# A change to a kernel

A Trainium2 kernel in raw Bass. Each change is traced through the code before it is run; then its result is given, and at the end why.

## The inputs

From the reference program:

~~~python
kernel_name = 'mk_conv_preact_d2_conv_nchw128_fa776f'
_drawn_inputs = setup_inputs
def setup_inputs(seed: int = 0):
    np.random.seed(seed)
    _w = jnp.asarray
    def _rec_inputs():
        import jax
        import jax.numpy as jnp
        _gk = jax.random.key(seed)
        x = -0.0003929 + 0.9999 * jax.random.normal(jax.random.fold_in(_gk, 1), (8, 128, 128, 128), jnp.float32)
        return x
    x = _rec_inputs()
    def _L0_conv_setup():
        import jax, jax.numpy as jnp
        import numpy as np
        HEADS = 4
        DIM_HEAD = 32
        DIM = 128
        HIDDEN = HEADS * DIM_HEAD
        key = jax.random.key(seed)
        k1, k2, k3, k4 = jax.random.split(key, 4)
        B, C, H, W = (8, DIM, 128, 128)
        x = jax.random.normal(k1, (B, C, H, W), dtype=jnp.float32)
        w_qkv = jax.random.normal(k2, (3 * HIDDEN, DIM), dtype=jnp.float32) * (1.0 / np.sqrt(DIM))
        w_out = jax.random.normal(k3, (DIM, HIDDEN), dtype=jnp.float32) * (1.0 / np.sqrt(HIDDEN))
        b_out = jax.random.normal(k4, (DIM,), dtype=jnp.float32) * 0.01
        return {'x': x, 'w_qkv': w_qkv, 'w_out': w_out, 'b_out': b_out}
    _L0_conv_all = _L0_conv_setup()
    _L0_conv_in = {k: v for k, v in _L0_conv_all.items() if k in ('w_qkv', 'w_out', 'b_out', )}
    del _L0_conv_all
    def _L1_conv_setup():
        import jax, jax.numpy as jnp
        import numpy as np
        K = 3
        OUT = 128
        PAD = K // 2
        key = jax.random.key(seed)
        k1, k2 = jax.random.split(key)
        x = jax.random.normal(k1, (32, 128, 56, 56), dtype=jnp.float32)
        weight = jax.random.normal(k2, (K * K * OUT, 128), dtype=jnp.float32) * 0.05
        return {'x': x, 'weight': weight}
    _L1_conv_all = _L1_conv_setup()
    _L1_conv_in = {k: v for k, v in _L1_conv_all.items() if k in ('weight', )}
    del _L1_conv_all
    return {
        "x": x,
        "L0_conv_w_qkv": _L0_conv_in["w_qkv"],
        "L0_conv_w_out": _L0_conv_in["w_out"],
        "L0_conv_b_out": _L0_conv_in["b_out"],
        "L1_conv_weight": _L1_conv_in["weight"],
    }
def setup_inputs(seed=0):
    import zlib
    import numpy as np
    out = dict(_drawn_inputs(seed))
    spreads = {}
    factors = {'L0_conv_b_out': 6.295}
    for name, (base, spread) in spreads.items():
        noise = np.random.default_rng([zlib.crc32(name.encode()), seed]).standard_normal(out[name].shape)
        drawn = base * np.exp(spread * noise) if base else spread * noise
        out[name] = jnp.asarray(drawn.astype(out[name].dtype))
    for name, factor in factors.items():
        out[name] = (out[name] * factor).astype(out[name].dtype)
    return out
~~~

## The kernel

This version passes the check below. Parts that the changes do not touch are left out, as marked.

~~~python
from contextlib import ExitStack
import numpy as np
import concourse.bass as bass
import concourse.mybir as mybir
IMAGES, CH, HEIGHT, WIDTH = 8, 128, 128, 128
PIXELS = HEIGHT * WIDTH
GROUPS = 32
HEADS = 4
KSIZE = 3
EPS = 1e-5
HUGE = 3.0e38
HALF = 512
BLOCK = 2 * HALF
BLOCKS = PIXELS // BLOCK
# ... lines 15 to 18 left out
RING = 4
FIRST_PLACES = tuple([("ring", n) for n in range(4)] + [("points", n) for n in range(3)] + [("tiles", n) for n in range(4)]
                     + [("pair", n) for n in range(2)] + [("e_block", n) for n in range(2)] + [("et", 0)])
TILE_ROWS = 16
TILES = HEIGHT // TILE_ROWS
ALL_TILES = IMAGES * TILES
QUADS = TILE_ROWS // 4
UNITS = 6
PAIRS = UNITS // 2
CONV_BANKS = 3
PADDED = WIDTH + 2
# ... lines 30 to 35 stand in the diff
FAR = 1.0 / (2.0 * P2 * (P2 - 1.0))
NEAR = 1.0 / (2.0 * (1.0 - P2))
TAPS = ((FAR, P1 * FAR, P2 * FAR), (FAR, -P1 * FAR, P2 * FAR), (NEAR, NEAR, NEAR), (NEAR, -NEAR, NEAR),
        (1.0 / P2, 0.0, 0.0), (0.0, 0.0, 1.0))
WITH_CENTRE = 4
MOMENT_GROUPS = tuple((b, b + 1) for b in range(0, BLOCKS, 2))
HEAD_BLOCKS = 8
FIRST_GROUPS = (tuple(range(HEAD_BLOCKS)),) + MOMENT_GROUPS[HEAD_BLOCKS // 2:]
def groups_of(q):
    return MOMENT_GROUPS if q else FIRST_GROUPS
def groups_until(q):
    return sum(len(groups_of(i)) for i in range(q))
# ... lines 48 to 53 left out
def unit_events(k):
    t, i = divmod(k, UNITS)
    ahead = t + 1 < ALL_TILES
    first, last = t % TILES == 0, t % TILES == TILES - 1
    out = [("unit", k)]
    split_last = not native_pair(t, 2)
    if i == 0:
        out += [("high", t, 2)] if t and split_last else []
        out += [] if first else [("edge", t - 1)]
        out += [("differences", t + 1)] if ahead else []
    elif i == 1:
        out += [("take_far", t)]
        out += [] if first else [("send", t - 1)]
        out += [("low", t, 2)] if t and split_last else []
        out += [("far", t + 1)] if ahead else []
    elif i == 2:
        out += [("far_sums", t)]
        out += [("high", t + 1, 0)] if ahead and not native_pair(t + 1, 0) else []
        out += [("weighted", t + 1)] if ahead else []
    elif i == 3:
        out += [("take_near", t)] + ([("far_rows", t)] if t < ALL_TILES - 1 else [])
        out += [("low", t + 1, 0)] if ahead and not native_pair(t + 1, 0) else []
        out += [("near", t + 1)] if ahead else []
    elif i == 4:
        out += [("near_sums", t)]
        out += [("row_end", t)] if first else []
        out += [("high", t + 1, 1), ("outer", t + 1)] if ahead else []
    else:
        out += [("origin", t)]
        if t == ALL_TILES - 1:
            out += [("first_rows", t), ("row_end", t), ("edge", t), ("last_row", t)]
        elif last:
            out += [("row_end", t), ("edge", t), ("send", t)]
        out += [("low", t + 1, 1), ("ends", t + 1), ("load_tile", t + 3)] if ahead else []
    return out
FIRST_TILE = {(0, 6): [("differences", 0)], (0, 7): [("outer", 0)], (0, 12): [("far", 0)], (0, 13): [("weighted", 0)],
              (0, 14): [("near", 0)], (0, 15): [("ends", 0), ("load_tile", 2)],
              (1, 0): [("high", 0, 0), ("low", 0, 0)], (1, 1): [("high", 0, 1), ("low", 0, 1)],
              (1, 2): [("high", 0, 2), ("low", 0, 2)]}
FIRST_STATS = (2, 2, 1, 2, 1, 2, 1, 2, 1, 1, 1, 0, 0, 0, 0, 0)
def moment_events(q, b):
    if b == 0:
# ... lines 96 to 102 stand in the diff
        out += [("weights_high", p, u), ("weights_low", p, u)]
    return out
def stat_events(q, b):
    i, at = (q + 1, (b + 4,)) if b < 12 else (q + 2, (b - 12,))
    if q == 1 and b < 4:
        at = (2 * b, 2 * b + 1)
    return [event for j in at for event in (("stat", i, j), ("load_stat", BLOCKS * (i - 1) + j + 2))] if i < IMAGES else []
def first_step_events():
    out = [("load_tile", 0), ("load_tile", 1)]
    pending = iter(range(BLOCKS))
    for b in range(BLOCKS):
        out += {12: [("mean", 1), ("deviation", 1)], 13: [("variance", 1), ("eps", 1)]}.get(b, [])
        out += [("key", b + 1), ("turn", b, 0)] if b else [("turn", b, 0), ("key", b + 1)]
        out += [("max", b + 1), ("evict", b, 0), ("exp", b + 1)]
        out += [("gram", b - 1), ("add_gram", b - 1)] if b else [("add_cov", 0, 0)]
        out += [("scale_key", 1)] if b == 14 else []
        out += [("moments", 1)] if b == 11 else []
# ... lines 120 to 133 stand in the diff
    out = []
    p = q - 1
    def chain(n):
# ... lines 137 to 143 stand in the diff
            if n == 7:
                beside.insert(beside.index(("outer", beside[0][1] // UNITS + 1)), ("root", p))
            out.extend(beside)
        out += compose_events(p, (0, 1, 2)) + compose_events(p, (3, 4, 5))
        for k in units:
            out.extend(unit_events(k))
        return out
    if q == 0:
        return first_step_events()
    for b in range(BLOCKS):
        s = BLOCKS * q + b
        first_unit = UNITS_PER_BLOCK * (s - BLOCKS - LAG)
        chained, composes = b < LAG, b == LAG
        def work(n):
            out.extend(unit_events(first_unit + n) if first_unit >= 0 else [])
        out += [("turn", s, 0)]
        if composes:
            out.extend(compose_events(p, (0, 1, 2)))
        out += [("key", s + 1)] if s + 1 < ALL_BLOCKS else []
        out += [("evict", s, 0)]
        out += [("key_high", s + 2)] if s + 2 < ALL_BLOCKS else []
        if chained:
            chain(3 * b)
        if q + 1 < IMAGES:
# ... lines 168 to 181 stand in the diff
        out += [("scale_key", q + 1)] if q + 1 < IMAGES and b == 14 else []
        out += [("evict", s, 1)]
        if composes:
            work(0)
        work(1)
        out += [("gram", s)]
        out += [("key_low", s + 2)] if s + 2 < ALL_BLOCKS else []
        out += [("exp", s + 1)] if s + 1 < ALL_BLOCKS else []
# ... lines 190 to 199 stand in the diff
def build(nc, x, w_key, w_value, w_query, w_out, b_out, w_top, w_middle, w_bottom, identity, group_mean, head_mask, out):
    f32, f32r = mybir.dt.float32, mybir.dt.float32r
    ALU, ACT = mybir.AluOpType, mybir.ActivationFunctionType
    ctx = ExitStack()
    with ctx:
        def sb(name, shape, dt=f32):
            return ctx.enter_context(nc.sbuf_tensor(name, shape, dt))
        def ps(name, shape):
            return ctx.enter_context(nc.psum_tensor(name, shape, f32))
        def sem(name):
            return ctx.enter_context(nc.semaphore(name))
        x_ring = sb("x_ring", [CH, RING, BLOCK])
# ... lines 212 to 237 left out
        cov = sb("cov", [CH, 2 * CH])
# ... lines 239 to 249 left out
        mask = sb("mask", [CH, CH])
        chain_sb = sb("chain_sb", [CH, CH])
        a_full = sb("a_full", [CH, CH])
        a_rows = sb("a_rows", [CH, CH])
        a_dev = sb("a_dev", [CH, CH])
        second = sb("second", [CH, CH])
        form = sb("form", [CH, CH])
        moments = sb("moments", [CH, 2])
        means = sb("means", [CH, 2, 2])
        rstd = sb("rstd", [CH, 2])
        b_mean = sb("b_mean", [CH, 2])
# ... lines 261 to 266 stand in the diff
        neg_pivot = sb("neg_pivot", [CH, 1])
        dev = sb("dev", [CH, 1])
        var_in = sb("var_in", [CH, 1])
        var_eps = sb("var_eps", [CH, 1])
        b_sb = sb("b_sb", [CH, 1])
        x1_offset = sb("x1_offset", [CH, 1])
        x1_means = sb("x1_means", [CH, 1])
        x1_twice = sb("x1_twice", [CH, 1])
        x1_both = sb("x1_both", [CH, 1])
        x1_bias = sb("x1_bias", [CH, 1])
        x1_group = sb("x1_group", [CH, 1])
# ... lines 278 to 299 left out
        constants_set = sem("constants_set")
        first_loaded = [sem(f"first_loaded{n}") for n in range(BLOCKS - RING)]
        ring_loaded = [sem(f"ring_loaded{n}") for n in range(RING)]
        pair_loaded = [sem(f"pair_loaded{n}") for n in range(2)]
        tile_loaded = [sem(f"tile_loaded{n}") for n in range(2)]
        head_turned = sem("head_turned")
        head_moved = sem("head_moved")
        head_summed = sem("head_summed")
        weights_step = sem("weights_step")
        first_stats = sem("first_stats")
        pivot_added = sem("pivot_added")
# ... lines 311 to 316 stand in the diff
        mean_done = sem("mean_done")
        dev_ready = sem("dev_ready")
        var_in_ready = sem("var_in_ready")
        var_done = sem("var_done")
        var_eps_ready = sem("var_eps_ready")
        rstd_ready = sem("rstd_ready")
        wk_now_ready = sem("wk_now_ready")
        wk_hi_ready = sem("wk_hi_ready")
        wk_ready = sem("wk_ready")
        key_hi_ready = sem("key_hi_ready")
        key_lo_ready = sem("key_lo_ready")
# ... lines 328 to 389 left out
        def moments_before(q, b):
            return groups_until(q) + sum(1 for group in groups_of(q) if group[-1] < max(b, HEAD_BLOCKS if q == 0 else 0))
# ... lines 392 to 422 left out
        def first_signal(n):
            kind, m = FIRST_PLACES[n]
            return ring_loaded[m] if kind == "ring" else first_loaded[n - RING], 16
# ... lines 426 to 430 left out
        def _(sp):
            def load_block(s):
                q, b = divmod(s, BLOCKS)
                sp.dma_start(x_ring[:, s % RING, :], x[q, :, b * BLOCK:(b + 1) * BLOCK]).then_inc(ring_loaded[s % RING], 16)
# ... lines 435 to 450 left out
            for n, src in enumerate((w_top, w_middle, w_bottom)):
# ... lines 452 to 459 left out
            for q in range(IMAGES + 1):
                for what, *at in step_events(q):
                    if what == "load":
                        if at[0] < ALL_BLOCKS:
                            sp.wait_ge(xt_done, 2 * (at[0] - RING) + 2)
                            load_block(at[0])
                    elif what == "load_stat":
                        if at[0] < BLOCKS * (IMAGES - 1):
                            sp.wait_ge(stat_done[at[0] % 2], at[0] // 2)
                            load_pair(at[0])
                    elif what == "load_tile":
# ... lines 471 to 475 left out
                    elif what in ("first_rows", "last_row"):
                        made = slice(0, 3) if what == "first_rows" else slice(3, 4)
                        sp.wait_ge(last_rows_made, 1 if what == "first_rows" else 2)
                        sp.dma_start(rows_of(out, at[0]).rearrange("c (t r w) -> c t r w", r=4, w=WIDTH)[:, :, made],
                                     stage[:, at[0] % 2, :, made]).then_inc(last_stored, 16)
                    elif what == "far_rows":
# ... lines 482 to 488 left out
        def _(pe):
# ... lines 490 to 531 left out
                    if native:
                        last = pe.matmul(rows(conv_ps[:, k % CONV_BANKS, :]), native_weights(i)[:, w],
                                         native_window(t, i)[:, :, dx:dx + WIDTH], start=(c == 0), stop=(c == KSIZE - 1))
                        continue
                    last = three(rows(conv_ps[:, k % CONV_BANKS, :]), wc_hi[:, i, w], wc_lo[:, i, w],
                                 win_hi[:, i, :, dx:dx + WIDTH], win_lo[:, i, :, dx:dx + WIDTH], c == 0, c == KSIZE - 1)
                last.then_inc(unit_done, 1)
            def key(s):
                if s % BLOCKS == 0:
                    pe.wait_ge(wk_ready, s // BLOCKS + 1)
# ... lines 542 to 552 stand in the diff
                last.then_inc(key_done, 1)
            def turn(s, h):
                n = 2 * s + h
                if n:
                    pe.wait_ge(xt_ready, n)
                for i in range(SUB):
                    last = pe.transpose(xt_ps[:, i * 128:(i + 1) * 128],
                                        x_ring[:, s % RING, h * HALF + i * 128:h * HALF + (i + 1) * 128], ident[:, :])
                last.then_inc(xt_done, 1)
                pe.wait_ge(exp_ready, s + 1)
                if n:
# ... lines 564 to 588 left out
            def moment_product(q, n):
                group = groups_of(q)[n]
                last_block = BLOCKS * q + group[-1]
                follower = group[-1] + 1
# ... lines 593 to 601 left out
                for b in group:
                    s = BLOCKS * q + b
                    pe.wait_ge(part_low_ready, splits(s))
                    for i in range(2 * SUB):
                        start, stop = b == group[0] and i == 0, b == group[-1] and i == 2 * SUB - 1
# ... lines 607 to 611 left out
            def chain(p, n):
# ... lines 613 to 634 left out
                elif n == 6:
                    pe.wait_ge(second_ready, p + 1)
                    last = pe.matmul(mat_ps, a_full[:, :], second[:, :], start=True, stop=True)
                elif n == 7:
                    last = column(VAR1, gmat[:, :], square_mean[:, :])
                else:
                    for g, u in enumerate((2, 4, 5)):
# ... lines 642 to 646 left out
            def step(q):
                for what, *at in step_events(q):
                    if what == "unit":
                        unit(at[0])
                    elif what == "key":
                        key(at[0])
                    elif what == "turn":
                        turn(*at)
                    elif what == "gram":
                        gram_product(at[0])
                    elif what == "cov":
                        moment_product(*at)
                    elif what == "chain":
                        chain(*at)
                    elif what == "compose":
                        compose(*at)
                    elif what == "mean":
                        pe.wait_ge(moments_ready, at[0] + 1)
                        pe.wait_ge(gram_added, BLOCKS * (at[0] - 1) + (11 if at[0] == 1 else 13))
                        pe.wait_ge(cov_added, moments_before(at[0] - 1, 10 if at[0] == 1 else 12))
                        column(MEAN, gmat[:, :], moments[:, 0:1]).then_inc(mean_done, 1)
                    elif what == "variance":
# ... lines 669 to 695 left out
            pe.wait_ge(moments_ready, 1)
            column(MEAN, gmat[:, :], moments[:, 0:1]).then_inc(mean_done, 1)
# ... lines 698 to 703 left out
        def _(act):
# ... lines 705 to 734 left out
                act.wait_ge(et_done, n + 1)
                act.activation(et[:, s % 2, h, :, :], et_ps.rearrange("n (s c) -> n s c", c=CH), ACT.Identity).then_inc(et_ready, 1)
            def part_high(s):
                act.wait_ge(xt_ready, 2 * s + 2)
                q, b = divmod(s, BLOCKS)
                act.wait_ge(cov_done, groups_until(q) + sum(1 for group in groups_of(q) if group[0] <= b - 2))
                act.activation(x_parts[:, s % 2, :, 0, :], xt[:, s % 2, :, 1:GRAM], ACT.Identity).then_inc(part_high_ready, 1)
            def key_high(s):
                act.wait_ge(ring_loaded[s % RING], 16 * (s // RING + 1))
                act.wait_ge(key_done, s)
# ... lines 745 to 756 stand in the diff
                if t:
                    act.wait_ge(unit_done, UNITS * (t - 1) + 2 * pair + 2)
                act.wait_ge(points_ready, PAIRS * t + pair + 1)
                act.activation(inner(pair_of(win_hi, pair)), pair_of(points, pair), ACT.Identity).then_inc(win_hi_ready, 1)
            def with_edges(dst, src, table):
                act.activation(dst[:, :, 1:WIDTH - 1], src[:, :, 1:WIDTH - 1], ACT.Identity, bias=table[:, 0:1])
                act.activation(dst[:, :, 0:1], src[:, :, 0:1], ACT.Identity, bias=table[:, 1:2])
                return act.activation(dst[:, :, WIDTH - 1:WIDTH], src[:, :, WIDTH - 1:WIDTH], ACT.Identity, bias=table[:, 2:3])
            def take_far(t):
                act.wait_ge(unit_done, UNITS * t + 1)
# ... lines 767 to 780 left out
                act.wait_ge(unit_done, UNITS * t + (5 if r == 0 else 6))
                at = conv_ps[:, 1, 0:WIDTH] if r == 0 else conv_ps[:, 2, (QUADS - 1) * WIDTH:QUADS * WIDTH]
                with_edges(rows(at), rows(at), edges[:, p % 2, 1 if r == 0 else 2, :]).then_inc(row_fixed, 1)
            def step(q):
                for what, *at in step_events(q):
                    if what == "exp":
                        exp_block(at[0])
                    elif what == "evict":
                        evict(*at)
                    elif what == "key_high":
                        key_high(at[0])
# ... lines 792 to 798 stand in the diff
                    elif what == "weights_high":
                        p, u = at
                        act.wait_ge(composed, UNITS * p + u + 1)
                        made = wc_hi[:, u, :]
                        if p + 1 == IMAGES and u in NATIVE_UNITS:
                            made = native_weights(u)
                        act.activation(made, conv_ps[:, u % CONV_BANKS, 0:KSIZE * CH], ACT.Identity).then_inc(weights_high, 1)
                    elif what == "take_far":
                        take_far(at[0])
                    elif what == "take_near":
                        take_near(at[0])
                    elif what == "far_rows":
                        act.wait_ge(far_summed, at[0] + 1)
                        act.activation(far_sum[:, :, 2:4], far_sum[:, :, 0:2], ACT.Identity, scale=P2).then_inc(far_rows_made, 1)
                    elif what == "row_end":
# ... lines 814 to 818 left out
        def _(dve):
            def then(signal, value, instruction):
                instruction.then_inc(signal, 1)
                dve.wait_ge(signal, value)
            def prepare_weights(part):
                g0, g1, g2 = (taps_of(n) for n in range(KSIZE))
                far, far_more, near, near_more, odd, last = (base[:, n, :] for n in range(UNITS))
                if part == 0:
                    dve.wait_ge(conv_weights_loaded, 16 * 3)
                    dve.tensor_tensor(near, g0, g2, ALU.add)
                    dve.scalar_tensor_tensor(out=far, in0=g2, scalar=P2, in1=g0, op0=ALU.mult, op1=ALU.add)
                    then(weights_step, 1, dve.tensor_scalar(odd, g1, P1, None, ALU.mult))
                elif part == 1:
                    dve.tensor_tensor(far_more, far, odd, ALU.subtract)
                    dve.tensor_tensor(near_more, near, g1, ALU.subtract)
                    then(weights_step, 2, dve.tensor_copy(last, g2))
                    dve.tensor_tensor(far, far, odd, ALU.add)
                    then(weights_step, 3, dve.tensor_tensor(near, near, g1, ALU.add))
                elif part == 2:
                    dve.tensor_scalar(far, far, FAR, None, ALU.mult)
                    dve.tensor_scalar(far_more, far_more, FAR, None, ALU.mult)
                    dve.tensor_scalar(near, near, NEAR, None, ALU.mult)
                elif part == 3:
                    dve.tensor_scalar(near_more, near_more, NEAR, None, ALU.mult)
                    then(weights_step, 4, dve.tensor_scalar(odd, g0, 1.0 / P2, None, ALU.mult))
                else:
                    for u in range(WITH_CENTRE):
                        done = dve.tensor_scalar(tap_ident[:, u, :], ident[:, :], TAPS[u][1], None, ALU.mult)
                    then(weights_step, 5, done)
# ... lines 848 to 861 stand in the diff
                            dve.wait_ge(stat_done[n], BLOCKS // 2)
                    then(moments_ready, i + 1, dve.bn_aggr(moments[:, :], x_stats[:, :]))
# ... lines 864 to 871 stand in the diff
            def take_deviation(i):
                dve.wait_ge(mean_done, i + 1)
                group = vec_ps[:, MEAN:MEAN + 1]
                dve.tensor_copy(means[:, i % 2, 0:1], group)
                dve.tensor_copy(means[:, i % 2, 1:2], moments[:, 0:1])
                dve.tensor_tensor(b_mean[:, i % 2:i % 2 + 1], b_sb[:, :], group, ALU.add)
                then(dev_ready, i + 1, dve.tensor_tensor(dev[:, :], moments[:, 0:1], group, ALU.subtract))
                dve.scalar_tensor_tensor(out=var_in[:, :], in0=dev[:, :], scalar=dev[:, 0:1], in1=moments[:, 1:2],
                                         op0=ALU.mult, op1=ALU.add if i < 2 else ALU.subtract).then_inc(var_in_ready, 1)
            def take_eps(i):
                dve.wait_ge(var_done, i + 1)
                dve.tensor_scalar(var_eps[:, :], vec_ps[:, VAR:VAR + 1], EPS, None, ALU.add).then_inc(var_eps_ready, 1)
            def scale_key(i):
# ... lines 885 to 887 left out
                then(wk_now_ready, i + 1, dve.tensor_scalar(wk_now[:, :], wk_raw[:, :], rstd[:, i % 2:i % 2 + 1], -1.0,
                                                            ALU.mult, ALU.mult))
                then(wk_hi_ready, i + 1, dve.tensor_copy(wk_hi[:, :], wk_now[:, :]))
                dve.tensor_tensor(wk_lo[:, :], wk_now[:, :], wk_hi[:, :].bitcast(f32), ALU.subtract).then_inc(wk_ready, 1)
            def running_max(s):
# ... lines 893 to 897 left out
                dve.tensor_scalar(e_block[:, s % 2, :], key_ps, 1.0, neg_max[:, before:before + 1],
                                  ALU.mult, ALU.min, accum_out=neg_max[:, b % 4:b % 4 + 1]).then_inc(max_ready, 1)
            def add_gram(s):
                q, b = divmod(s, BLOCKS)
                dve.wait_ge(gram_done, s + 1)
                if b == 0:
                    dve.tensor_copy(gram[:, :], gram_ps[:, 0:GRAM]).then_inc(gram_added, 1)
                    return
                dve.wait_ge(alpha_ready, (BLOCKS - 1) * q + b)
                dve.wait_ge(gram_added, s)
                dve.scalar_tensor_tensor(out=gram[:, :], in0=gram[:, :], scalar=alpha[:, b % 4:b % 4 + 1],
                                         in1=gram_ps[:, 0:GRAM], op0=ALU.mult, op1=ALU.add).then_inc(gram_added, 1)
            def part_low(s):
                dve.wait_ge(part_high_ready, splits(s))
# ... lines 912 to 918 stand in the diff
                dve.wait_ge(cov_done, groups_until(q) + n + 1)
                if q == 0 and n == 0:
                    dve.tensor_copy(cov[:, 0:CH], head_cov_ps).then_inc(cov_added, 1)
                    return
                if n == 0:
                    dve.tensor_copy(cov[:, :], cov_ps).then_inc(cov_added, 1)
                    return
                dve.wait_ge(cov_added, groups_until(q) + n)
                if q == 0 and n == 1:
                    dve.tensor_tensor(cov[:, 0:CH], cov[:, 0:CH], cov_ps[:, 0:CH], ALU.add)
                    dve.tensor_copy(cov[:, CH:2 * CH], cov_ps[:, CH:2 * CH]).then_inc(cov_added, 1)
                    return
                dve.tensor_tensor(cov[:, :], cov[:, :], cov_ps, ALU.add).then_inc(cov_added, 1)
            def take_second(p):
                dve.wait_ge(cov_added, groups_until(p + 1))
                then(second_ready, p + 1, dve.scalar_tensor_tensor(out=second[:, :], in0=cov[:, CH:2 * CH], scalar=2.0, in1=cov[:, 0:CH],
                                                                   op0=ALU.mult, op1=ALU.add))
            def fold(p, n):
# ... lines 937 to 942 left out
                if n == 0:
                    dve.wait_ge(gram_added, BLOCKS * (p + 1))
                    then(denom_ready, p + 1, dve.reciprocal(denom_inv[:, :], gram[:, 0:1]))
                    dve.tensor_scalar(gram[:, 1:GRAM], gram[:, 1:GRAM], denom_inv[:, 0:1], None, ALU.mult).then_inc(chain_in, 1)
                elif n == 1:
                    dve.tensor_scalar(chain_sb[:, :], mat_ps, mean, scale, ALU.subtract, ALU.mult).then_inc(chain_in, 1)
                elif n == 2:
                    dve.tensor_tensor(chain_sb[:, :], mat_ps, mask[:, :], ALU.mult).then_inc(chain_in, 1)
                elif n == 3:
                    dve.tensor_copy(chain_sb[:, :], mat_ps).then_inc(chain_in, 1)
                elif n == 4:
                    dve.scalar_tensor_tensor(out=a_full[:, :], in0=mat_ps, scalar=scale, in1=ident[:, :],
                                             op0=ALU.mult, op1=ALU.add).then_inc(chain_in, 1)
                elif n == 5:
                    of_group, of_means = vec_ps[:, MEANS:MEANS + 1], vec_ps[:, MEANS + 1:MEANS + 2]
                    then(offset_ready, p + 1, dve.tensor_tensor(x1_offset[:, :], b_mean[:, now:now + 1], of_group, ALU.subtract))
                    dve.scalar_tensor_tensor(out=x1_twice[:, :], in0=of_means, scalar=2.0, in1=x1_offset[:, :],
                                             op0=ALU.mult, op1=ALU.add)
                    dve.tensor_tensor(x1_means[:, :], x1_offset[:, :], of_means, ALU.add)
                    dve.tensor_copy(a_rows[:, :], mat_ps).then_inc(chain_in, 1)
                elif n == 6:
                    group = vec_ps[:, GROUP:GROUP + 1]
                    dve.tensor_copy(x1_group[:, :], group)
                    dve.tensor_tensor(x1_bias[:, :], x1_offset[:, :], group, ALU.subtract)
                    dve.tensor_tensor(x1_both[:, :], x1_twice[:, :], group, ALU.subtract).then_inc(chain_in, 1)
                elif n == 7:
                    then(form_ready, p + 1, dve.scalar_tensor_tensor(out=form[:, :], in0=mat_ps, scalar=1.0 / PIXELS,
                                                                     in1=a_rows[:, :], op0=ALU.mult, op1=ALU.mult))
                    then(form_summed, p + 1, dve.reduce_sum(form_sum[:, :], form[:, :], axis=mybir.AxisListType.X))
                    dve.scalar_tensor_tensor(out=square_mean[:, :], in0=x1_both[:, :], scalar=x1_bias[:, 0:1],
                                             in1=form_sum[:, :], op0=ALU.mult, op1=ALU.add).then_inc(chain_in, 1)
                elif n == 8:
                    dve.tensor_scalar(var1_eps[:, :], vec_ps[:, VAR1:VAR1 + 1], EPS, None, ALU.add).then_inc(var1_ready, 1)
                else:
                    table = edges[:, now, :, :]
                    sums = vec_ps[:, TAP_SUMS:TAP_SUMS + 9].rearrange("c (g k) -> c g k", k=3)
                    then(tap_sums_ready, p + 1, dve.tensor_tensor(tap_sums[:, :, :], sums, tap_factor[:, :, :], ALU.mult))
                    dve.tensor_tensor(table[:, :, 1:2], tap_sums[:, :, 1:2], tap_sums[:, :, 2:3], ALU.add)
                    then(sides_ready, p + 1, dve.tensor_tensor(table[:, :, 2:3], tap_sums[:, :, 0:1], tap_sums[:, :, 2:3], ALU.add))
                    then(middles_ready, p + 1, dve.tensor_tensor(table[:, :, 0:1], table[:, :, 1:2], tap_sums[:, :, 0:1], ALU.add))
                    dve.tensor_scalar(table[:, 0, :], table[:, 0, :], x1_group[:, 0:1], None, ALU.add).then_inc(edges_ready, 1)
            def root(p):
                dve.wait_ge(rstd1_ready, p + 1)
                then(std1_ready, p + 1, dve.tensor_tensor(std1[:, :], var1_eps[:, :], rstd1[:, :], ALU.mult))
                dve.tensor_tensor(offset_dev[:, :], x1_bias[:, :], rstd1[:, :], ALU.mult)
                dve.tensor_scalar(a_dev[:, :], a_rows[:, :], rstd1[:, 0:1], None, ALU.mult)
                dve.scalar_tensor_tensor(out=wc_made[:, :, :], in0=tap_ident[:, :, :], scalar=std1[:, 0:1],
                                         in1=base[:, 0:WITH_CENTRE, CENTRE], op0=ALU.mult, op1=ALU.add).then_inc(chain_in, 1)
            def differences(t):
# ... lines 992 to 995 left out
                dve.tensor_tensor(diffs[:, 1:3], lower[:, 0:2], lower[:, 2:4], ALU.subtract).then_inc(differences_ready, 1)
            def outer(t):
# ... lines 998 to 1002 left out
                dve.tensor_tensor(diffs[:, 0:4:3], above[:, 0:4:3], below[:, 0:4:3], ALU.subtract).then_inc(outer_ready, 1)
# ... lines 1004 to 1006 left out
            def far(t):
# ... lines 1008 to 1012 left out
                dve.scalar_tensor_tensor(out=made[0], in0=diffs[:, 1], scalar=-P1, in1=diffs[:, 2],
                                         op0=ALU.mult, op1=ALU.subtract)
                dve.scalar_tensor_tensor(out=made[1], in0=diffs[:, 1], scalar=P1, in1=diffs[:, 2],
                                         op0=ALU.mult, op1=ALU.subtract).then_inc(points_ready, 1)
            def weigh(t):
                lower = x_tile[:, t % 2, 1:1 + TILE_ROWS, :].rearrange("c (t r) w -> c t r w", r=4)
                dve.scalar_tensor_tensor(out=weighted[:, :, :, :], in0=lower[:, :, 0:2], scalar=-P2, in1=lower[:, :, 2:4],
                                         op0=ALU.mult, op1=ALU.add).then_inc(weighted_ready, 1)
            def near(t):
                dve.wait_ge(weighted_ready, t + 1)
                dve.tensor_tensor(points[:, 2], weighted[:, :, 1], weighted[:, :, 0], ALU.add)
                dve.tensor_tensor(points[:, 3], weighted[:, :, 1], weighted[:, :, 0], ALU.subtract).then_inc(points_ready, 1)
            def ends(t):
# ... lines 1026 to 1030 left out
                dve.scalar_tensor_tensor(out=made, in0=diffs[:, 0:2], scalar=P2, in1=diffs[:, 2:4],
                                         op0=ALU.mult, op1=ALU.subtract).then_inc(points_ready, 1)
            def low(t, pair):
                dve.wait_ge(win_hi_ready, windows_split(t, pair))
                dve.tensor_tensor(inner(pair_of(win_lo, pair)), pair_of(points, pair),
                                  inner(pair_of(win_hi, pair)).bitcast(f32), ALU.subtract).then_inc(win_lo_ready, 1)
            def far_sums(t):
# ... lines 1038 to 1042 left out
                dve.tensor_tensor(far_sum[:, :, 0], rows(far_sb[:, :]), product, ALU.add)
                dve.scalar_tensor_tensor(out=far_sum[:, :, 1], in0=product, scalar=-P1, in1=rows(far2_sb[:, :]),
                                         op0=ALU.mult, op1=ALU.add).then_inc(far_summed, 1)
            def near_sums(t):
# ... lines 1047 to 1051 left out
                dve.tensor_tensor(stage[:, t % 2, :, 2], rows(near_sb[:, :]), product, ALU.add)
                dve.tensor_tensor(stage[:, t % 2, :, 1], rows(near_sb[:, :]), product, ALU.subtract).then_inc(near_summed, 1)
            def origin(t):
# ... lines 1055 to 1058 left out
                dve.tensor_tensor(stage[:, t % 2, :, 0], stage[:, t % 2, :, 2], rows(conv_ps[:, 1, :]),
                                  ALU.add).then_inc(origin_added, 1)
            def edge(t):
# ... lines 1062 to 1067 left out
                dve.tensor_tensor(stage[:, t % 2, :, 3], stage[:, t % 2, :, 1], rows(conv_ps[:, 2, :]),
                                  ALU.add).then_inc(edge_added, 1)
            def first_rows(t):
                dve.wait_ge(far_summed, t + 1)
                dve.wait_ge(origin_added, t + 1)
                dve.tensor_tensor(stage[:, t % 2, :, 0:2], stage[:, t % 2, :, 0:2], far_sum[:, :, 0:2], ALU.add)
                dve.scalar_tensor_tensor(out=stage[:, t % 2, :, 2], in0=far_sum[:, :, 0], scalar=P2,
                                         in1=stage[:, t % 2, :, 2], op0=ALU.mult, op1=ALU.add).then_inc(last_rows_made, 1)
            def last_row(t):
                dve.wait_ge(edge_added, t + 1)
                dve.scalar_tensor_tensor(out=stage[:, t % 2, :, 3], in0=far_sum[:, :, 1], scalar=P2 - 1.0,
                                         in1=stage[:, t % 2, :, 3], op0=ALU.mult, op1=ALU.add).then_inc(last_rows_made, 1)
            def step(q):
                tile_work = {"differences": differences, "outer": outer, "far": far, "weighted": weigh, "near": near, "ends": ends, "low": low,
                             "far_sums": far_sums, "near_sums": near_sums, "origin": origin, "edge": edge,
                             "first_rows": first_rows, "last_row": last_row, "fold": fold, "root": root, "max": running_max, "add_gram": add_gram,
                             "add_cov": add_moments, "split_low": part_low, "key_low": key_low, "second": take_second, "pivot": pivot, "moments": take_moments,
                             "deviation": take_deviation, "eps": take_eps, "scale_key": scale_key, "prepare": prepare_weights}
                for what, *at in step_events(q):
# ... lines 1087 to 1093 stand in the diff
                        if p + 1 == IMAGES and u in NATIVE_UNITS:
                            continue
                        dve.wait_ge(weights_high, UNITS * p + u + 1)
                        dve.tensor_tensor(wc_lo[:, u, :], conv_ps[:, u % CONV_BANKS, 0:KSIZE * CH],
                                          wc_hi[:, u, :].bitcast(f32), ALU.subtract).then_inc(weights_low, 1)
            for n in range(BLOCKS):
                signal, value = first_signal(n)
                dve.wait_ge(signal, value)
                for h in range(2):
                    j = 2 * n + h
                    ins = dve.bn_stats(x_stats[:, 6 * j:6 * j + 6], first_place(n)[:, h * HALF:(h + 1) * HALF])
# ... lines 1105 to 1117 left out
        def _(pool):
# ... lines 1119 to 1125 left out
            for g, factor in enumerate((1.0 / NEAR, -P2, -1.0)):
# ... lines 1127 to 1132 left out
            for q in range(IMAGES + 1):
                for what, *at in step_events(q):
                    if what == "root":
                        pool.wait_ge(var1_ready, at[0] + 1)
                        pool.tensor_tensor(rstd1[:, :], var1_eps[:, :], minus_half[:, :], ALU.pow).then_inc(rstd1_ready, 1)
                    elif what == "eps":
                        root_of(at[0])
                    elif what == "send":
# ... lines 1141 to 1144 left out
                        pool.dma_start(rows_of(out, t), stage[:, t % 2].rearrange("c t r w -> c (t r w)"),
                                       accum_op=ALU.add).then_inc(stage_added[t % 2], 16)
_ORDER = ["x", "w_key", "w_value", "w_query", "w_out", "b_out", "w_top", "w_middle", "w_bottom", "identity", "group_mean", "head_mask"]
def kernel(x, L0_conv_w_qkv, L0_conv_w_out, L0_conv_b_out, L1_conv_weight):
# ... lines 1149 to 1156 left out
    arrays = {
        "x": x.reshape(IMAGES, CH, PIXELS),
# ... lines 1159 to 1169 left out
    args = [nc.dram_tensor(f"in_{n}", arrays[n].shape, mybir.dt.float32, kind="ExternalInput").ap() for n in _ORDER]
    args.append(nc.dram_tensor("out", (IMAGES, CH, PIXELS), mybir.dt.float32, kind="ExternalOutput").ap())
# ... lines 1172 to 1174 left out
~~~

## The check

Each version is built for the chip and then run in the instruction-level simulator with its race detector on. The run must end, and the outputs must be finite and agree with the reference within bounds. A version can fail by a data race, a semaphore race, a deadlock, NaN or inf, wrong values, a read of memory that it has not written, or a refusal by the build. The simulator fills memory that was never written with NaN and refuses most reads of bytes that still belong to an earlier tile.

## Change 1, to the kernel above

~~~diff
--- before.py
+++ after.py
@@ -30,6 +30,7 @@
 COLUMNS = (0, 2, 1)
 CENTRE = slice((KSIZE - 1) * CH, KSIZE * CH)
 CHAIN = 9
+FIRST_PARTED = BLOCKS + 2
 UNITS_PER_BLOCK = 3
 LAG = 3
 P1, P2 = 2.0, 4.0
@@ -96,7 +97,7 @@
         q, b = q - 1, BLOCKS
     if q < 0 or (q == 0 and b == HEAD_BLOCKS):
         return []
-    return [(what, q, n) for n, group in enumerate(groups_of(q)) if group[-1] == b - 1 for what in ("cov", "add_cov")]
+    return [(q, n) for n, group in enumerate(groups_of(q)) if group[-1] == b - 1]
 def compose_events(p, units):
     out = [("compose", p, u) for u in units]
     for u in units:
@@ -120,14 +121,14 @@
         out += [("split_low", b - 1)] if b > HEAD_BLOCKS else []
         out += [("turn", b, 1), ("evict", b, 1)]
         out += [] if b < HEAD_BLOCKS else [("split_high", b)]
-        out += moment_events(0, b) if b else []
+        for at in moment_events(0, b) if b else []:
+            out += [("cov", *at), ("add_cov", *at)]
         out += [("prepare", b - 1)] if 1 <= b < 6 else []
         out.append(("load", b + RING))
         for _ in range(FIRST_STATS[b]):
             j = next(pending)
             out += [("stat", 1, j), ("load_stat", j + 2)]
         out += FIRST_TILE.get((0, b), [])
-        out += [("key_high", BLOCKS), ("key_low", BLOCKS)] if b == 14 else [("key_high", BLOCKS + 1), ("key_low", BLOCKS + 1)] if b == 15 else []
     out += [("gram", BLOCKS - 1), ("add_gram", BLOCKS - 1), ("split_low", BLOCKS - 1), ("fold", 0, 0), ("pivot", 2)]
     return out
 def step_events(q):
@@ -137,7 +138,8 @@
         out.extend([("chain", p, n), ("fold", p, n + 1)])
     if q == IMAGES:
         units = iter(range(UNITS_PER_BLOCK * (q * BLOCKS - BLOCKS - LAG), UNITS * ALL_TILES))
-        out += moment_events(q, 0) + [("second", p)]
+        for at in moment_events(q, 0):
+            out += [("cov", *at), ("add_cov", *at), ("second", p)]
         for n in range(CHAIN):
             chain(n)
             beside = unit_events(next(units))
@@ -168,14 +170,16 @@
             out += {13: [("mean", q + 1), ("deviation", q + 1)], 14: [("variance", q + 1), ("eps", q + 1)]}.get(b, [])
         if not composes:
             work(0)
-        out += moment_events(q, b)
-        out += [("second", p)] if b == 0 else []
+        sums = [("add_cov", *at) for at in moment_events(q, b)] + ([("second", p)] if b == 0 else [])
+        out += [("cov", *at) for at in moment_events(q, b)]
+        out += sums if chained else []
         if composes:
             out.extend(compose_events(p, (3, 4, 5)))
-        out += [("turn", s, 1)]
+        out += [("turn", s, 1), ("load", s + RING)]
         if chained:
             chain(3 * b + 1)
         out += [("max", s + 1)] if s + 1 < ALL_BLOCKS else []
+        out += [] if chained else sums
         if b == 12 and q + 1 < IMAGES:
             out += [("moments", q + 1)]
             out += [("pivot", q + 2)] if q + 2 < IMAGES else []
@@ -190,10 +194,11 @@
         out += [("root", p)] if chained and b == LAG - 1 else []
         out += [("split_high", s), ("add_gram", s), ("split_low", s)]
         out += [("fold", q, 0)] if b == BLOCKS - 1 else []
-        work(2)
+        beside = unit_events(first_unit + 2) if first_unit >= 0 else []
+        out += beside[:2]
         if chained:
             chain(3 * b + 2)
-        out.append(("load", s + RING))
+        out += beside[2:]
         out += stat_events(q, b)
         out += FIRST_TILE.get((q, b), [])
     return out
@@ -261,6 +266,10 @@
         edges = sb("edges", [CH, 2, 3, 3])
         x_stats = sb("x_stats", [CH, HALVES * 6])
         x_sums = sb("x_sums", [CH, 2, BLOCKS])
+        odd_moments = sb("odd_moments", [CH, 2])
+        odd_mean = sb("odd_mean", [CH, 1])
+        odd_square = sb("odd_square", [CH, 1])
+        twice = sb("twice", [CH, 2])
         totals = sb("totals", [CH, 2])
         averages = sb("averages", [CH, 2])
         pivot_sum = sb("pivot_sum", [CH, 1])
@@ -311,6 +320,7 @@
         pivot_ready = sem("pivot_ready")
         stat_summed = sem("stat_summed")
         stat_done = [sem(f"stat_done{n}") for n in range(2)]
+        shared_ready = sem("shared_ready")
         totals_ready = sem("totals_ready")
         averages_ready = sem("averages_ready")
         moments_ready = sem("moments_ready")
@@ -542,11 +552,11 @@
                 if s:
                     pe.wait_ge(exp_ready, s)
                 pe.wait_ge(ring_loaded[s % RING], 16 * (s // RING + 1))
-                if s >= BLOCKS:
-                    pe.wait_ge(key_lo_ready, s - BLOCKS + 1)
+                if s >= FIRST_PARTED:
+                    pe.wait_ge(key_lo_ready, s - FIRST_PARTED + 1)
                 for h in range(2):
                     half = slice(h * HALF, (h + 1) * HALF)
-                    if s < BLOCKS:
+                    if s < FIRST_PARTED:
                         last = pe.matmul(key_ps[:, half], wk_now[:, :], x_ring[:, s % RING, half], start=True, stop=True)
                     else:
                         last = three(key_ps[:, half], wk_hi[:, :], wk_lo[:, :], key_hi[:, half], key_lo[:, half], True, True)
@@ -745,12 +755,13 @@
                 act.activation(key_hi[:, :], x_ring[:, s % RING, :], ACT.Identity).then_inc(key_hi_ready, 1)
             def statistics(i, j):
                 n = BLOCKS * (i - 1) + j
+                summed = n - BLOCKS + 1 - (BLOCKS // 2 if i > 2 else j // 2)
                 if j == 0:
                     act.wait_ge(pivot_ready, i - 1)
                 act.wait_ge(pair_loaded[n % 2], 16 * (n // 2 + 1))
                 act.activation(x_pair[:, n % 2, :], x_pair[:, n % 2, :], ACT.Identity, bias=neg_pivot[:, 0:1],
                                accum_out=x_sums[:, 0, j:j + 1]).then_inc(stat_summed, 1)
-                act.wait_ge(stat_summed, n - BLOCKS + 1)
+                act.wait_ge(stat_summed, summed)
                 act.activation(x_pair[:, n % 2, :], x_pair[:, n % 2, :], ACT.Square,
                                accum_out=x_sums[:, 1, j:j + 1]).then_inc(stat_done[n % 2], 1)
             def high(t, pair):
@@ -792,7 +803,7 @@
                     elif what == "split_high":
                         part_high(at[0])
                     elif what == "stat":
-                        if at[0] > 1:
+                        if at[0] > 2 or at[0] == 2 and at[1] % 2 == 0:
                             statistics(*at)
                     elif what == "high":
                         high(*at)
@@ -848,14 +859,35 @@
             def statistics(i, j):
                 dve.wait_ge(pair_loaded[j % 2], 16 * ((BLOCKS * (i - 1) + j) // 2 + 1))
                 for h in range(2):
-                    n = 2 * j + h
+                    n = 2 * (j if i == 1 else j // 2) + h
                     ins = dve.bn_stats(x_stats[:, 6 * n:6 * n + 6], x_pair[:, j % 2, h * HALF:(h + 1) * HALF])
                 ins.then_inc(stat_done[j % 2], 1)
             def pivot(i):
                 dve.wait_ge(pair_loaded[0], 16 * (BLOCKS // 2 * (i - 1) + 1))
                 then(pivot_added, i - 1, dve.reduce_sum(pivot_sum[:, :], x_pair[:, 0, 0:HALF], axis=mybir.AxisListType.X))
                 dve.tensor_scalar(neg_pivot[:, :], pivot_sum[:, :], -1.0 / HALF, None, ALU.mult).then_inc(pivot_ready, 1)
+            def shared_moments():
+                for n in range(2):
+                    dve.wait_ge(stat_done[n], BLOCKS)
+                dve.reduce_sum(totals[:, :], x_sums[:, :, 0:BLOCKS:2], axis=mybir.AxisListType.X)
+                then(shared_ready, 1, dve.bn_aggr(odd_moments[:, :], x_stats[:, 0:6 * BLOCKS]))
+                then(shared_ready, 2, dve.tensor_tensor(odd_mean[:, :], odd_moments[:, 0:1], neg_pivot[:, :], ALU.add))
+                dve.scalar_tensor_tensor(out=twice[:, 0:1], in0=totals[:, 0:1], scalar=2.0 / PIXELS, in1=odd_mean[:, :],
+                                         op0=ALU.mult, op1=ALU.add)
+                then(shared_ready, 3,
+                     dve.scalar_tensor_tensor(out=odd_square[:, :], in0=odd_mean[:, :], scalar=odd_mean[:, 0:1], in1=odd_moments[:, 1:2],
+                                              op0=ALU.mult, op1=ALU.add))
+                then(shared_ready, 4,
+                     dve.scalar_tensor_tensor(out=twice[:, 1:2], in0=totals[:, 1:2], scalar=2.0 / PIXELS, in1=odd_square[:, :],
+                                              op0=ALU.mult, op1=ALU.add))
+                then(shared_ready, 5, dve.tensor_scalar(averages[:, :], twice[:, :], 0.5, None, ALU.mult))
+                dve.scalar_tensor_tensor(out=moments[:, 1:2], in0=averages[:, 0:1], scalar=averages[:, 0:1],
+                                         in1=averages[:, 1:2], op0=ALU.mult, op1=ALU.subtract)
+                then(moments_ready, 3, dve.tensor_tensor(moments[:, 0:1], averages[:, 0:1], neg_pivot[:, :], ALU.subtract))
             def take_moments(i):
+                if i == 2:
+                    shared_moments()
+                    return
                 if i < 2:
                     if i:
                         for n in range(2):
@@ -864,8 +896,8 @@
                     return
                 for n in range(2):
                     dve.wait_ge(stat_done[n], BLOCKS // 2 * i)
-                then(totals_ready, i - 1, dve.reduce_sum(totals[:, :], x_sums[:, :, :], axis=mybir.AxisListType.X))
-                then(averages_ready, i - 1, dve.tensor_scalar(averages[:, :], totals[:, :], 1.0 / PIXELS, None, ALU.mult))
+                then(totals_ready, i - 2, dve.reduce_sum(totals[:, :], x_sums[:, :, :], axis=mybir.AxisListType.X))
+                then(averages_ready, i - 2, dve.tensor_scalar(averages[:, :], totals[:, :], 1.0 / PIXELS, None, ALU.mult))
                 dve.scalar_tensor_tensor(out=moments[:, 1:2], in0=averages[:, 0:1], scalar=averages[:, 0:1],
                                          in1=averages[:, 1:2], op0=ALU.mult, op1=ALU.subtract)
                 then(moments_ready, i + 1, dve.tensor_tensor(moments[:, 0:1], averages[:, 0:1], neg_pivot[:, :], ALU.subtract))
@@ -912,7 +944,7 @@
                 dve.tensor_tensor(x_parts[:, s % 2, :, 1, :], xt[:, s % 2, :, 1:GRAM],
                                   x_parts[:, s % 2, :, 0, :].bitcast(f32), ALU.subtract).then_inc(part_low_ready, 1)
             def key_low(s):
-                dve.wait_ge(key_hi_ready, s - BLOCKS + 1)
+                dve.wait_ge(key_hi_ready, s - FIRST_PARTED + 1)
                 dve.wait_ge(key_done, s)
                 dve.tensor_tensor(key_lo[:, :], x_ring[:, s % RING, :], key_hi[:, :].bitcast(f32), ALU.subtract).then_inc(key_lo_ready, 1)
             def add_moments(q, n):
@@ -1087,7 +1119,7 @@
                     if what in tile_work:
                         tile_work[what](*at)
                     elif what == "stat":
-                        if at[0] == 1:
+                        if at[0] == 1 or at[0] == 2 and at[1] % 2:
                             statistics(*at)
                     elif what == "weights_low":
                         p, u = at
~~~

### Trace

**Step 1. Hunks, in order.**
- `FIRST_PARTED = BLOCKS + 2` = 18 is added.
- `moment_events` returns bare `(q, n)` pairs. Step 0 and the last step rebuild the `cov`/`add_cov` events.
- Step 0 drops `key_high`/`key_low` for blocks 16 and 17.
- In steps 1 to 7, `cov` stays and `add_cov` moves behind `max` on unchained blocks. `load` moves behind `turn(s,1)`. The third unit's events are split around the chain.
- New [CH,1] or [CH,2] buffers: `odd_moments`, `odd_mean`, `odd_square`, `twice`. New semaphore: `shared_ready`.
- `key` uses `wk_now` on raw `x_ring` for s < 18. The `key_lo_ready` and `key_hi_ready` values shift by 2.
- Image 2 statistics are split: even j on ACT, odd j on DVE. `stat_summed`, `totals_ready` and `averages_ready` values change.

**Step 2. Key path counts.** The first `key_high` is now at s = 16, for block 18, and makes `key_hi_ready` 1. `key_low(18)` waits 18-18+1 = 1 and makes `key_lo_ready` 1; `key(18)` waits 1. Block 19 gives 2 everywhere, and block 127 gives 110. All three counts agree.

**Step 3. Does `key(16)` or `key(17)` read `wk_now` early, or is it overwritten under them?** `key(16)` waits `wk_ready` ≥ 2. That increment comes after `then(wk_now_ready, 2, ...)` on DVE, so the new `wk_now` is complete. Its next writer is `scale_key(2)` at s = 30. By then DVE has run `max(17)`, which uses the finished `key_ps`, and `key_low(18)`, which waits `key_done` ≥ 18 and so covers `key(17)`. The guard lines of `scale_key` are left out, but these printed waits suffice. `wk_now` holds the same scaled, negated weight that `wk_hi` and `wk_lo` split, and the plain fp32 product is the form used for blocks 0 to 15.

**Step 4. Removed waits: can `x_ring` be reloaded under a reader?** `load(s+4)` still waits `xt_done` ≥ 2s+2. For s = 16, PE has issued `key(16)` before `turn(16,1)`, and matmuls complete in program order. For s ≥ 18, ACT and DVE reads precede `key(s)` through `key_lo_ready`. Only the place of the load in SP's list changed.

**Step 5. Can the earlier load block SP?** It waits for `turn(s,1)`, emitted just before it. That turn needs `evict(s,0)` and `exp(s)`, both already emitted. The following `load_stat`, stores and tile loads are not needed by that turn. No cycle appears.

**Step 6. Is each moment sum emitted once, with the right count?** At q = 1, b = 0 the pair is (0, last group), chained, giving `cov`, `add_cov`, `second`. At b = 2 it is chained again. At b = 4, 6, ..., 14 the sum goes behind `max(s+1)`. Block b = 3 has no group ending at 2. At q = 8 one group matches, so `second` is emitted once. `cov_added` still rises in group order.

**Step 7. Could delaying `add_cov` deadlock or let PE write its bank?** Between `cov` and the delayed `add_cov`, PE has only `turn(s,1)`. DVE has `max(s+1)`, whose `key(s+1)` was issued earlier in the block. Even if hidden lines of `turn` wait on `cov_added`, DVE can reach it. `gram(s)` still comes after `add_cov`; its own waits are left out. `mean(q+1)` at b = 13 waits for the groups below block 12, summed at b = 12. `eps` at b = 14 stands before `cov`. The chain, which uses the same small PSUM views, runs only on chained blocks, where the sum was not moved behind it.

**Step 8. Split of unit events.** At q = 2 the chained blocks start at units 39, 42 and 45. For unit 41 the cut leaves `unit, origin` first, then chain 2 and fold 3, then `low, ends, load_tile`. For unit 44 it is `unit, far_sums`, chain 5, then the rest. For unit 47 chain 8 and fold 9 come before `row_end, edge, send`. Does fold 9 overwrite the table that `row_end` reads? Fold 9 writes `edges[:, p % 2]` with p = 1, while tile 7 belongs to image 0, parity 0. The parities differ, so the table is safe. At q = 1 `beside` is empty.

**Step 9. Semaphores of the shared statistics.** `stat_done[0]` gets 8 from DVE for image 1, then 8 from ACT. `stat_done[1]` gets 8 and 8 from DVE. `load_pair(n)` waits n//2, the count after n-2: for n = 18 that is 9, met by `statistics(2,0)`. `shared_moments` waits 16 on both, and image 2's last stats are at q = 1, b = 11, before b = 12. The engine change on `stat_done[0]` is ordered: ACT waits `pair_loaded` for n = 16, whose load waited for 8.

**Step 10. `stat_summed`.** For i = 2, j = 0, 2, 14: j+1-j/2 = 1, 2, 8. For i = 3, j = 0: 32-16+1-8 = 9, and 8 increments came before. For i = 3, j = 15: 24. All exact. `totals_ready` and `averages_ready` start at image 3 with i-2 = 1, since the new path uses `shared_ready` 1 to 5.

**Step 11. Unwritten bytes or overwritten data?** ACT fills even columns of `x_sums`; `x_sums[:, :, 0:BLOCKS:2]` reads exactly those eight. DVE writes `x_stats` entries 2*(j//2)+h, that is 0 to 15 for j = 1 to 15, and `bn_aggr` reads 96 columns = 16 entries. `moments(1)` read the old entries at step 0, b = 11. Slot 1 of `x_pair` stays raw for image 2, because ACT touches only slot 0. Image 3's ACT stats wait `pivot_ready` ≥ 2, issued after `shared_moments`, which protects both `x_sums` and `neg_pivot`.

**Step 12. Same-engine reads.** The Trainium skill's Vector page says the drain does not make a same-engine read-after-write safe. `totals` is followed by `bn_aggr` and a wait on it before being read. `odd_moments`, `odd_mean` and `odd_square` each have their own `then`. `twice[:, 0:1]` is followed by waits 3 and 4 before `averages`, which has wait 5.

**Step 13. Arithmetic and legality.** `odd_mean` is m-p; `odd_square` is (m-p)²+v. The even sums times 2/PIXELS are means over 8192 pixels, and the half-sum is the full average. Column 1 becomes avg²-E = -variance, and `take_deviation(2)` subtracts it. Column 0 adds the pivot back, and `moments_ready` reaches 3. Operands are small SBUF columns. The new buffers hold 24 bytes; the full space total cannot be formed.

**Step 14. Weighing.** No printed line yields a fault. The riskiest new access is image 3's ACT write of `x_sums` against the `totals` read, closed by `act.wait_ge(pivot_ready, i - 1)`. The remaining risk is the bank guards in left-out lines after `add_cov` moved. The forecast is a pass.

Verdict before the run: it passes the check (chance of passing: 86 in 100).

### Result

The version passed the check.

## Why change 1 passed

A near version deadlocked:

~~~text
DeadlockException: Deadlock detected!
simulate(): machine quiescent with 12 timeline(s) still parked — deadlock:
  Core 0: DVE waits for PE, PE waits for DVE.
  Core 0: DVE is stuck at I-17306 (EventSemaphore, just before kernel.py:981): chain_out (Sem167) is 1 and must be >= 2. PE I-1755 (Matmult, kernel.py:634) would add 1, but PE is stuck at it; 70 more instructions would add to it.
  Core 0: PE is stuck at I-1755 (Matmult, kernel.py:634): cov_added (Sem163) is 4 and must be >= 5. DVE I-17313 (TensorTensor, kernel.py:962) would add 1, but comes 5 instructions after I-17306, where DVE is stuck; 56 more instructions would add to it.
[cut]
~~~

From that version to this one:

~~~diff
--- before.py
+++ after.py
@@ -171,5 +171,7 @@
         if not composes:
             work(0)
+        sums = [("add_cov", *at) for at in moment_events(q, b)] + ([("second", p)] if b == 0 else [])
         out += [("cov", *at) for at in moment_events(q, b)]
+        out += sums if chained else []
         if composes:
             out.extend(compose_events(p, (3, 4, 5)))
@@ -178,6 +180,5 @@
             chain(3 * b + 1)
         out += [("max", s + 1)] if s + 1 < ALL_BLOCKS else []
-        out += [("add_cov", *at) for at in moment_events(q, b)]
-        out += [("second", p)] if b == 0 else []
+        out += [] if chained else sums
         if b == 12 and q + 1 < IMAGES:
             out += [("moments", q + 1)]
~~~

On the chained block b = 0 the sum must stand before fold 2, which waits for the chain's second product, in the shared event list. This version adds `out += sums if chained else []` right after `cov`. It defers the sums behind `max` only where `chained` is false.

The near version put `add_cov` behind `max` on every block, and so behind `chain(3 * b + 1)` on the chained ones. At q = 1, b = 0 that call emits chain 1 and fold 2 of image 0. The counts fit. `FIRST_GROUPS` has 1 + 4 = 5 groups, so the last group's sum is the fifth `cov_added`. DVE sat before fold 2, with `chain_out` 1 and 2 required. PE sat at a product needing `cov_added` 5. The remainders agree: 72 chain products less chain 0 and chain 1 leave 70, and 61 sums less 5 leave 56. The PE product is therefore most likely chain 1; its wait stands in left-out lines. DVE runs its events in order, so it could not reach the sum.

On unchained blocks only `turn(s, 1)` stands on PE between `cov` and the deferred sum, and the `key(s + 1)` that `max` needs comes earlier. The rule, no wait ahead of an increment that it depends on, comes from the code and the message.

On a chip. No chip run of this version is shown, and a pass in the simulator leaves that open.

The trace in hindsight. The forecast was right. Step 7 decided it: the chain "runs only on chained blocks, where the sum was not moved behind it". That is the order whose loss deadlocked the near version. Its "uses the same small PSUM views" rests on left-out lines, as does its remark about `turn`. The message shows a `cov_added` wait on PE, likely in the chain, without giving its reason.

Step 8 is false where it says "At q = 1 `beside` is empty": that holds for b = 0 to 2 only. At b = 3, s = 19, `first_unit` is 0 and `beside` is `unit_events(2)`. No chain stands between the two slices there, so nothing changes.

The other counts hold when recomputed. The pass settles for the simulator the doubt in step 14 about bank guards after the move.

To carry over. When an engine's increment is moved later in an event list shared by several engines, check each moved-over event for a wait on that engine whose producer itself needs the increment, separately for each branch such as `chained`.
